# A change to a kernel

A Trainium2 kernel in raw Bass. Each change is traced through the code before it is run; then its result is given, and at the end why.

## The inputs

From the reference program:

~~~python
kernel_name = 'mk_decoder_preln_d1_seqx_r4_f136d1'
~~~

The reference program's inputs, by name, type and shape:

~~~text
x: float32 [4, 512, 256]
ctx_1024: float32 [4, 512, 256]
L0_attn_W_in: float32 [768, 256]
L0_attn_conv_w: float32 [384, 1, 4]
L0_attn_conv_b: float32 [384]
L0_attn_W_g: float32 [768, 384]
L0_attn_b_g: float32 [768]
L0_attn_forget_base: float32 [384]
L0_attn_W_out: float32 [256, 384]
L0_xattn_wq: float32 [256, 256]
L0_xattn_bq: float32 [256]
L0_xattn_wk: float32 [256, 256]
L0_xattn_bk: float32 [256]
L0_xattn_wv: float32 [256, 256]
L0_xattn_bv: float32 [256]
L0_xattn_wo: float32 [256, 256]
L0_xattn_bo: float32 [256]
L0_xattn_pos_bias: float32 [512, 512]
L0_xattn_gamma: float32 [256]
L0_xattn_beta: float32 [256]
L0_xattn_w1: float32 [256, 1024]
L0_xattn_b1: float32 [1024]
L0_xattn_w2: float32 [1024, 256]
L0_xattn_b2: float32 [256]
L0_ffn_wqkv: float32 [2, 256, 1536]
L0_ffn_q_scale: float32 [2, 64]
L0_ffn_k_scale: float32 [2, 64]
L0_ffn_wo: float32 [2, 512, 256]
L0_ffn_ln_g: float32 [2, 256]
L0_ffn_ln_b: float32 [2, 256]
L0_ffn_w1: float32 [2, 256, 1364]
L0_ffn_b1: float32 [2, 1364]
L0_ffn_w2: float32 [2, 682, 256]
L0_ffn_b2: float32 [2, 256]
~~~

## The kernel

This version passes the check below. Parts that the changes do not touch are left out, as marked.

~~~python
from contextlib import ExitStack
import concourse.bass as bass
from concourse import mybir
F32 = mybir.dt.float32
F32R = mybir.dt.float32r
ALU = mybir.AluOpType
ACT = mybir.ActivationFunctionType
AX_X = mybir.AxisListType.X
P = 128
NB, T, D = 4, 512, 256
TT = T // P
NT = NB * TT
KD = D // P
# ... lines 14 to 18 left out
LAYERS, HEADS, DH = 2, 8, 64
INNER = HEADS * DH
KI = INNER // P
# ... lines 22 to 25 left out
WM_PIECE = 356
WM_QUARTER = WM_PIECES * WM_PIECE
WIN_COLS, WG_COLS = KD * 2 * RH, KR * 2 * RH
W1_COLS, W2_COLS = KD * 2 * HID, KH * D
WM_COLS = NB * WM_QUARTER
HFULL = (KH - 1) * P
G_LAST = 64
L_LAST = 64
# ... lines 34 to 39 stand in the diff
BETA_EPS = 1e-6
FAR = 1e30
C_CONVW, C_CONVB, C_BG, C_FB = 0, 12, 15, 21
C_BQ, C_BK, C_BV, C_B1 = 24, 26, 28, 30
NCOL = 38
# ... lines 45 to 48 left out
def build(nc, x, ctx_in, cols_in, rows_in, w_in, w_gate, w_out, wq, wk, wv, wo_x, pos_bias,
          w1_x, w2_x, lcols_in, qk_scale, rope, wqkv, wo_l, wm_l, out):
    with ExitStack() as ctx:
        def sb(name, shape, dt=F32, stack=ctx):
            return stack.enter_context(nc.sbuf_tensor(name, shape, dt))
        def signals(names):
            return [ctx.enter_context(nc.semaphore(n)) for n in names.split()]
        bank = [ctx.enter_context(nc.psum_tensor(f"bank{i}", [P, 512], F32)) for i in range(8)]
        stream = sb("stream", [P, NT, D])
        cols = sb("cols", [P, NCOL])
        ident = sb("ident", [P, P])
        minus_half = sb("minus_half", [P, 2 * HEADS])
        mask = sb("mask", [P, 2 * P])
# ... lines 62 to 69 left out
        inner = sb("inner", [P, NT, D])
        w_stage = sb("w_stage", [P, KD * 3 * INNER])
# ... lines 72 to 74 left out
        wo_sb = sb("wo_sb", [P, KI, D])
# ... lines 76 to 87 left out
        emb = sb("emb", [P, NT, D], stack=st12)
# ... lines 89 to 135 left out
        wqkv_hi = sb("wqkv_hi", [P, KD, 3 * INNER], F32R)
        wqkv_lo = sb("wqkv_lo", [P, KD, 3 * INNER], F32R)
# ... lines 138 to 141 left out
        q_t = sb("q_t", [P, KI, P])
        squares = sb("squares", [P, 2, INNER])
        rot = sb("rot", [P, 4, INNER])
        wm_hi = sb("wm_hi", [P, WM_COLS], F32R)
        wm_lo = sb("wm_lo", [P, WM_COLS], F32R)
        q_tok = sb("q_tok", [P, 2, INNER])
        k_tok = sb("k_tok", [P, 2, INNER])
# ... lines 149 to 152 left out
        v_tok = sb("v_tok", [P, TT, INNER])
# ... lines 154 to 157 left out
        shifted = sb("shifted", [P, TT, P])
        h_t = sb("h_t", [P, KD, T])
        shifts = (shifted, squares[:, 0, :].rearrange("p (t c) -> p t c", c=P))
        st_att = ExitStack()
        rsum_heads = sb("rsum_heads", [P, HEADS, DH], stack=st_att)
# ... lines 163 to 171 stand in the diff
        hidden_lo = sb("hidden_lo", [P, KH - 1, T], F32R)
        (x0_in, xr_in, col_in, w1s_in, wg_in, aft_in, ctx_sem, pos_in, mlp_in) = signals(
            "x0_in xr_in col_in w1s_in wg_in aft_in ctx_sem pos_in mlp_in")
        (pool_ready, fb_step, fb_vec, ready_consts) = signals("pool_ready fb_step fb_vec ready_consts")
# ... lines 176 to 187 left out
        (c_zero, c_tab, c_xs, c_xt, c_xt_out, c_p, c_sq, c_v, c_ss, c_clip, c_rn, c_rq, c_rope, c_add,
         c_kn, c_t, c_kt, c_qt, c_qk, c_tt, c_ex, c_pt, c_pt_out, c_pv, c_ri, c_rb, c_rt, c_rt_out, c_ot_out,
         c_wo, c_res) = signals(
            "c_zero c_tab c_xs c_xt c_xt_out c_p c_sq c_v c_ss c_clip c_rn c_rq c_rope c_add c_kn c_t "
            "c_kt c_qt c_qk c_tt c_ex c_pt c_pt_out c_pv c_ri c_rb c_rt c_rt_out c_ot_out c_wo c_res")
# ... lines 193 to 207 left out
        tiles = lambda b: bass.ts(b, TT) if not isinstance(b, int) else slice(b * TT, (b + 1) * TT)
# ... lines 209 to 212 left out
        def wait_alone(engine, sem, value):
            engine.wait_ge(sem, value)
            if not isinstance(value, int):
                engine.nop(nofuse=True)
        @block.sync
        def _(sp):
# ... lines 219 to 224 left out
            sp.dma_start(stream[:, 2 * TT:NT, :], xv[:, 2 * TT:NT, :]).then_inc(xr_in, 16)
# ... lines 226 to 232 left out
            for i, src in enumerate((wq, wk, wv)):
                sp.dma_start(w_raw[:, i * KD * D:(i + 1) * KD * D], src.rearrange("p k n -> p (k n)"))\
# ... lines 235 to 237 left out
            sp.wait_ge(a_in, 6 * NB)
            sp.dma_start(emb[:, 0:NT - TT, :], cv[:, 0:NT - TT, :]).then_inc(ctx_sem, 16)
            sp.wait_ge(a_full, 6 * NB)
            sp.dma_start(emb[:, NT - TT:NT, :], cv[:, NT - TT:NT, :]).then_inc(ctx_last, 16)
# ... lines 242 to 247 stand in the diff
                sp.dma_start(wo_sb[:, :, :], wo_l[l]).then_inc(wo_in, 16)
            def load_mlp(l, b):
                sp.dma_start(w_stage[:, 0:WM_QUARTER], wm_l[l, :, b * WM_QUARTER:(b + 1) * WM_QUARTER])\
                    .then_inc(wm_in, 16)
            def stack_weights(l):
# ... lines 253 to 255 left out
                for row, src in ((0, hi[0:HLAST + 1, :]), (HLAST + 1, lo[0:FIT, :]), (L_LAST, hi[0:HLAST, :]),
                                 (L_LAST + HLAST, lo[FIT:HLAST, :]), (P - 1, lo[HLAST:HLAST + 1, :])):
                    sp.dma_start(dst[row:row + src.shape[0], :], src).then_inc(w2_stacked, 16)
            def stack_last(m):
                src = last_in[:, :].bitcast(F32)
                sp.wait_ge(d_hi, KH * m + 1)
                sp.dma_start(src[HLAST + 1:L_LAST, :], src[0:FIT, :]).then_inc(d_stacked, 16)
                sp.dma_start(src[L_LAST + HLAST:P - 1, :], src[FIT:HLAST, :]).then_inc(d_stacked, 16)
            def shift(l, b):
                m = l * NB + b
                dst = shifts[b % 2]
                sp.wait_ge(c_res, l * NT + b * TT + TT)
                if b == 1:
                    sp.wait_ge(c_ss, NT * (l + 1))
# ... lines 270 to 298 left out
        def _(pool):
            pool.memset(ident[:, :], 0.0).then_inc(pool_ready, 1)
            pool.memset(minus_half[:, :], -0.5).then_inc(pool_ready, 1)
            pool.memset(raw[:, :, 0:TAPS - 1], 0.0).then_inc(pool_ready, 1)
            pool.memset(mask[:, :], 0.0).then_inc(pool_ready, 1)
            pool.memset(quarter[:, :], 0.25 * (1.0 + BETA_EPS)).then_inc(pool_ready, 1)
            pool.wait_ge(pool_ready, 5)
            pool.affine_select(out=ident[:, :], in_=ident[:, :], compare_op=ALU.not_equal, fill=1.0, base=0,
                               pattern=[[-1, P]], channel_multiplier=1).then_inc(ready_consts, 1)
            pool.affine_select(out=mask[:, :], in_=mask[:, :], compare_op=ALU.is_ge, fill=FAR, base=P,
                               pattern=[[-1, 2 * P]], channel_multiplier=1).then_inc(pool_ready, 1)
            pool.wait_ge(pool_ready, 6)
            pool.affine_select(out=mask[:, :], in_=mask[:, :], compare_op=ALU.is_ge, fill=FAR, base=0,
                               pattern=[[1, 2 * P]], channel_multiplier=-1).then_inc(ready_consts, 1)
            def rstd_of(n):
                wait_alone(pool, n_aggr, 4 * n + 4)
                pool.tensor_scalar(var_eps[:, :], mean_var[:, :, 1], 1.0, LN_EPS, ALU.mult, ALU.add)\
# ... lines 316 to 318 left out
            def round_conv(b):
                for j in range(KR):
# ... lines 321 to 323 left out
                    pool.tensor_scalar(conv_hi[:, j, :], convs[b % 2][:, j, :], 1.0, 0.0, ALU.mult, ALU.add)\
# ... lines 325 to 334 left out
            for k in range(KR):
                raw_k = w_raw[:, WIN_COLS + k * 2 * RH:WIN_COLS + (k + 1) * 2 * RH]
                pool.tensor_scalar(w_gate_hi[:, k, :], raw_k, 1.0, 0.0, ALU.mult, ALU.add).then_inc(wg_hi, 1)
# ... lines 338 to 363 left out
            def add_b2(b):
# ... lines 365 to 367 left out
                pool.tensor_tensor(a_b2[:, :, :], a_tok[:, :, :],
                                   rows[:, R_B2:R_B2 + 1, :].to_broadcast([P, TT, D]), ALU.add).then_inc(b_ab2, 1)
# ... lines 370 to 379 left out
            for i, (hi, lo) in enumerate(pieces):
                pool.tensor_scalar(hi, raw_piece(i, hi), 1.0, 0.0, ALU.mult, ALU.add).then_inc(wx_hi, 1)
# ... lines 382 to 409 left out
            def copy_tile(n, tile, par, batch_done):
                pool.wait_ge(b_res, batch_done)
                if not (isinstance(n, int) and n < 2):
                    wait_alone(pool, c_xt, n - 1)
                pool.tensor_copy(x_tile[:, par, :], inner[:, tile, :]).then_inc(c_xs, 1)
            def rotate(n, par):
                for i, dst in enumerate((q_tok, k_tok)):
                    pool.wait_ge(c_rope, 6 * n + 3 * i + 3)
                    if not (isinstance(n, int) and n < 2):
                        pool.wait_ge(c_t, 2 * n - 2)
                    pool.tensor_tensor(dst[:, par, :], rot[:, 2 * i, :], rot[:, 2 * i + 1, :], ALU.add)\
                        .then_inc(c_add, 1)
            def spread_sums(n):
                pool.wait_ge(c_rt, n)
                wait_alone(pool, c_ri, n + 1)
                pool.tensor_copy(rsum_heads[:, :, :], row_rsum[:, :].unsqueeze(2).to_broadcast([P, HEADS, DH]))\
                    .then_inc(c_rb, 1)
            def rnorm(n, par):
                pool.wait_ge(c_ss, n + 1)
                if not (isinstance(n, int) and n == 0):
# ... lines 430 to 439 left out
            def split_mlp_weights(l, b, piece):
                m = l * NB + b
                src = w_stage[:, piece * WM_PIECE:(piece + 1) * WM_PIECE]
                dst = bass.ds(b * WM_QUARTER + piece * WM_PIECE, WM_PIECE)
                wait_alone(pool, wm_in, 16 * m + 16)
                pool.tensor_copy(wm_hi[:, dst], src).then_inc(wm_copied, 1)
                pool.wait_ge(wm_copied, WM_PIECES * m + piece + 1)
                pool.tensor_tensor(wm_lo[:, dst], src, wm_hi[:, dst].bitcast(F32), ALU.subtract)\
                    .then_inc(wm_split, 1)
            def zero_first(l):
                pool.wait_ge(c_ss, NT * (l + 1))
                pool.memset(shifts[1][0:1, 0, :], 0.0).then_inc(d_zero, 1)
            def last_columns(l):
                pool.wait_ge(wm_split, WM_PIECES * NB * (l + 1))
                for dst, src in ((w1_last_hi, wm_hi), (w1_last_lo, wm_lo)):
                    cols_of = src[:, 0:W1_COLS].bitcast(F32).rearrange("p (k n) -> p k n", k=KD)
                    pool.tensor_copy(dst[:, :, 0:HLAST], cols_of[:, :, HFULL:HID]).then_inc(w1_last, 1)
                    pool.tensor_copy(dst[:, :, G_LAST:G_LAST + HLAST], cols_of[:, :, HID + HFULL:2 * HID])\
                        .then_inc(w1_last, 1)
# ... lines 459 to 469 stand in the diff
                    split_mlp_weights(l, b, w - 1)
            def mlp_rstd(m):
                wait_alone(pool, d_aggr, 4 * m + 4)
                pool.tensor_scalar(var_eps[:, :], mean_var[:, :, 1], 1.0, LN_EPS, ALU.mult, ALU.add)\
# ... lines 474 to 498 left out
            for l in range(LAYERS):
                n0 = l * NT
# ... lines 501 to 511 left out
                if l < LAYERS - 1:
                    for w in range(3):
                        copy_tile(n0 + NT + w, w, w % 2, (l + 1) * NB + 1)
                    for w in range(2):
                        rotate(n0 + NT + w, w)
                        rnorm(n0 + NT + w, w)
            for b in range(NB):
                pool.wait_ge(b_res, NB * LAYERS + b + 1)
                pool.tensor_tensor(stream[:, tiles(b), :], stream[:, tiles(b), :], inner[:, tiles(b), :], ALU.add)\
                    .then_inc(out_sum, 1)
        @block.vector
        def _(dve):
# ... lines 524 to 529 left out
            def norm_apply(n, b, to_inner):
                dve.wait_ge(n_rstd, n + 1)
                for t in range(TT):
# ... lines 533 to 537 left out
                    elif t == TT - 1:
# ... lines 539 to 546 left out
            def conv_taps(b, j):
                dve.wait_ge(a_tap0, 3 * b + j + 1)
                for k in range(1, TAPS):
                    ins = dve.scalar_tensor_tensor(
                        convs[b % 2][:, j, :], raw[:, j, TAPS - 1 - k:TAPS - 1 - k + T],
                        cols[:, C_CONVW + TAPS * j + TAPS - 1 - k:C_CONVW + TAPS * j + TAPS - k],
                        convs[b % 2][:, j, :], ALU.mult, ALU.add)
# ... lines 554 to 567 left out
            def recurrence(b):
# ... lines 569 to 574 left out
                for j in range(KR):
                    dve.wait_ge(a_xs, 3 * b + j + 1)
                    dve.tensor_tensor_scan(scanned[:, j, :], alpha[:, j, :], th_in[:, j, :], 0.0, ALU.mult,
                                           ALU.add).then_inc(a_scan, 1)
# ... lines 579 to 591 left out
            def embed(b, n):
# ... lines 593 to 600 left out
                dve.tensor_tensor(normed[:, :, :], normed[:, :, :], emb[:, tiles(b), :], ALU.add).then_inc(b_emb, 1)
            def keys_values(b):
# ... lines 603 to 610 left out
                for m in range(KD):
                    dve.wait_ge(b_kmax, 4 * b + 2 + m + 1)
                    dve.tensor_scalar(kstat[:, m, 2:3], kstat[:, m, 1:2], cols[:, C_BK + m:C_BK + m + 1], None,
                                      ALU.add).then_inc(b_kbias, 1)
                for m in range(KD):
                    dve.wait_ge(b_full, 6 * b + 2 + m + 1)
                    dve.wait_ge(b_ek, 2 * b + m + 1)
                    dve.scalar_tensor_tensor(ekv[:, m, :], bank[4 + m][:, :], cols[:, C_BV + m:C_BV + m + 1],
                                             ek[:, m, :], ALU.add, ALU.mult).then_inc(b_ekv, 1)
# ... lines 620 to 630 left out
            def lstat(i, s, src, done, of):
                for t in range(TT):
                    dve.wait_ge(done, of + t // 2 + 1)
                    dve.bn_stats(lstats[:, s, t, :], src[:, t, :]).then_inc(l_stats, 1)
# ... lines 635 to 637 left out
            def norm_affine(i, s, src, dst, order, done):
# ... lines 639 to 643 left out
                for t in range(TT):
                    dve.wait_ge(l_mid, 4 * order + t + 1)
                    dve.scalar_tensor_tensor(dst[:, t, :], src[:, t, :], lrstd[:, s, t:t + 1], rows[:, R_BETA, :],
                                             ALU.mult, ALU.add).then_inc(done, 1)
# ... lines 648 to 688 left out
            dve.tensor_tensor(fb_tmp[:, 2, :], fb_tmp[:, 2, :], fb_tmp[:, 0, :], ALU.add).then_inc(fb_vec, 1)
# ... lines 690 to 773 left out
            def tables(l):
                for i in range(4):
                    s = qk_scale_sb[:, l, i // 2, :].unsqueeze(1)
                    sign = (-QK_SCALE, 1.0)[i // 2]
                    src = rope_sb[:, i, :, :]
                    dst = rope_l[:, i, :, :]
                    if i % 2:
                        for lo, other in ((0, DH // 2), (DH // 2, 0)):
                            dve.scalar_tensor_tensor(dst[:, :, lo:lo + DH // 2], src[:, :, lo:lo + DH // 2], sign,
                                                     s[:, :, other:other + DH // 2].to_broadcast([P, TT, DH // 2]),
                                                     ALU.mult, ALU.mult).then_inc(c_tab, 1)
                    else:
                        dve.scalar_tensor_tensor(dst, src, sign, s.to_broadcast([P, TT, DH]), ALU.mult, ALU.mult)\
                            .then_inc(c_tab, 1)
            def rope_products(n, w, i):
                src = bank[i][:, :].rearrange("p (h d) -> p h d", d=DH)
                dve.wait_ge(c_sq, 2 * n + i + 1)
                if not (isinstance(n, int) and n == 0):
                    dve.wait_ge(c_add, 2 * n - 1 + i)
                cos = rope_l[:, 2 * i, w:w + 1, :].to_broadcast([P, HEADS, DH])
                dve.tensor_tensor(rot[:, 2 * i, :].rearrange("p (h d) -> p h d", d=DH), src, cos, ALU.mult)\
                    .then_inc(c_rope, 1)
                rotated = rot[:, 2 * i + 1, :].rearrange("p (h d) -> p h d", d=DH)
                for lo, other in ((0, DH // 2), (DH // 2, 0)):
                    sin = rope_l[:, 2 * i + 1, w:w + 1, lo:lo + DH // 2].to_broadcast([P, HEADS, DH // 2])
                    dve.tensor_tensor(rotated[:, :, lo:lo + DH // 2], src[:, :, other:other + DH // 2], sin,
                                      ALU.mult).then_inc(c_rope, 1)
            def sum_squares(n):
                dve.wait_ge(c_sq, 2 * n + 2)
                dve.wait_ge(c_clip, n)
                dve.tensor_reduce(norms[:, 0, :], squares[:, :, :].rearrange("p i (h d) -> p (i h) d", d=DH), AX_X,
                                  ALU.add).then_inc(c_ss, 1)
            def norm_keys(n, par):
                dve.wait_ge(c_add, 2 * n + 2)
                dve.wait_ge(c_rn, n + 1)
                k = k_tok[:, par, :].rearrange("p (h d) -> p h d", d=DH)
# ... lines 810 to 824 stand in the diff
                dve.wait_ge(c_rb, n)
# ... lines 826 to 832 stand in the diff
                    .then_inc(c_ot_out, 1)
            def att_residual(n, tile):
# ... lines 835 to 859 stand in the diff
                    for i in range(TT):
                        mlp_stats(l * NB, 0, i, 0)
                elif w == 2:
                    mlp_norm(l * NB, 0, 0)
                else:
                    input_low(l * NB)
            def x_low(n, w, src):
                dve.wait_ge(c_xt_out, n + 1)
                columns = slice(w * P, (w + 1) * P)
                dve.tensor_tensor(x_lo[:, :].rearrange("p (c t) -> p c t", t=T + 1)[:, :, columns],
                                  src.rearrange("p (c t) -> p c t", t=P),
                                  x_hi[:, :].bitcast(F32).rearrange("p (c t) -> p c t", t=T + 1)[:, :, columns],
                                  ALU.subtract).then_inc(c_xt_lo, 1)
            def mlp_stats(m, b, t, par):
                dve.wait_ge(landed[par], 32 * (m // 2) + 32)
                for i, src in enumerate((inner[:, b * TT + t, 0:P], shifts[par][:, t, :])):
                    dve.bn_stats(stats[:, t, 6 * i:6 * i + 6], src).then_inc(d_stats, 1)
            def mlp_aggr(m):
                for t in range(TT):
                    wait_alone(dve, d_stats, 8 * m + 2 * t + 2)
                    dve.bn_aggr(mean_var[:, t, :], stats[:, t, :]).then_inc(d_aggr, 1)
            def mlp_norm(m, b, par):
                dve.wait_ge(d_rstd, m + 1)
                dve.wait_ge(d_tp, 2 * m)
                for t in range(TT):
                    for i, src in enumerate((inner[:, b * TT + t, 0:P], shifts[par][:, t, :])):
                        dve.tensor_scalar(normed[:, t, i * P:(i + 1) * P], src, mean_var[:, t, 0:1],
# ... lines 887 to 892 left out
            def split_qkv(l, i):
                for k in range(KD):
                    part = slice(i * INNER, (i + 1) * INNER)
                    dve.wait_ge(wq_hi, 6 * l + 2 * i + k + 1)
                    dve.tensor_tensor(wqkv_lo[:, k, part], w_stage[:, :].rearrange("p (k n) -> p k n", k=KD)[:, k, part],
                                      wqkv_hi[:, k, part].bitcast(F32), ALU.subtract).then_inc(wq_lo, 1)
            def ahead(l, step):
                n0 = l * NT
                if step == 0:
                    tables(l)
                elif step == 1:
                    split_qkv(l, 0)
                elif step == 2:
# ... lines 906 to 908 left out
                elif step == 3:
                    split_qkv(l, 2)
                elif step == 4:
                    dve.wait_ge(c_tab, 6 * l + 6)
                    rope_products(n0, 0, 0)
                elif step == 5:
                    rope_products(n0, 0, 1)
                    sum_squares(n0)
                elif step == 6:
                    norm_keys(n0, 0)
                    rope_products(n0 + 1, 1, 0)
                elif step == 7:
                    rope_products(n0 + 1, 1, 1)
                    sum_squares(n0 + 1)
                else:
                    x_low(n0 + 2, 2, bank[1][:, 0:D])
            def mlp(m, b, l, nxt, par):
# ... lines 926 to 933 left out
                for i, j in enumerate(CHUNKS):
# ... lines 935 to 938 left out
                    dve.scalar_tensor_tensor(hidden[0:r, i % 2, :], up[0:r, :],
                                             lcols[0:r, l, L_B1A + j:L_B1A + j + 1], hidden[0:r, i % 2, :], ALU.add,
# ... lines 941 to 1002 left out
        def _(act):
            def transposed_out(b):
                for c in range(KD):
                    act.wait_ge(a_tp, 2 * b + c + 1)
                    act.activation(t_hi[:, c, :], bank[c][:, :], ACT.Copy).then_inc(a_tp_out, 1)
            def taps(b):
# ... lines 1009 to 1013 left out
                for j in range(KR):
                    src = bank[2 + j % 4]
# ... lines 1016 to 1028 left out
            for half in (1, 0):
                for k in range(KD):
                    part = slice(half * RH, (half + 1) * RH)
                    act.activation(w_in_hi[:, k, part], w_raw[:, 0:WIN_COLS].rearrange("p (k n) -> p k n", k=KD)[:, k, part],
                                   ACT.Copy).then_inc(win_hi, 1)
# ... lines 1034 to 1039 left out
            act.activation(fb_tmp[:, 1, :], fb_tmp[:, 0, :], ACT.Exp, scale=-1.0).then_inc(fb_step, 1)
# ... lines 1041 to 1074 left out
            for t in range(TT):
                act.activation(ew[:, t, :], ew[:, t, :], ACT.Exp, bias=ew_stat[:, t, 1:2]).then_inc(e_exp, 1)
            gates(NB - 1)
            betas(NB - 1)
            def bias_transposed(j):
                act.wait_ge(e_tp, j + 1)
                act.activation(ew_t[:, j, :], bank[6 + j % 2][:, :], ACT.Copy).then_inc(e_tp_out, 1)
            def transposed_emb(b):
                for c in range(KD):
                    act.wait_ge(b_tp, 2 * b + c + 1)
                    act.activation(t_hi[:, c, :], bank[c][:, :], ACT.Copy).then_inc(b_tp_out, 1)
            def exps(b):
                for m in range(KD):
                    act.wait_ge(b_kbias, 2 * b + m + 1)
                    act.activation(ek[:, m, :], bank[2 + m][:, :], ACT.Exp, bias=kstat[:, m, 2:3]).then_inc(b_ek, 1)
                    if m:
                        exp_q(b, 0)
            def exp_q(b, m):
                act.wait_ge(b_full, 6 * b + 4 + m + 1)
                act.activation(eq[:, m, :], bank[m][:, :], ACT.Exp, bias=minus_bq[:, m:m + 1], scale=-1.0)\
                    .then_inc(b_eq, 1)
            def by_token(b):
                for i, dst in enumerate((ek_tok, ek_tok, ekv_tok, ekv_tok)):
                    h = i % 2
                    act.wait_ge(b_tk, 4 * b + i + 1)
                    act.activation(dst[:, 2 * h:2 * h + 2, :],
                                   bank[2 + (2 + i) % 4][:, :].rearrange("p (t d) -> p t d", t=2), ACT.Copy)\
                        .then_inc(b_tk_out, 1)
            def a_transposed(b):
                for c in range(KD):
                    act.wait_ge(b_ta, 2 * b + c + 1)
                    act.activation(a_hi[:, c, :], bank[2 + c][:, :], ACT.Copy).then_inc(b_ta_out, 1)
# ... lines 1107 to 1116 left out
            exps(0)
# ... lines 1118 to 1120 left out
            def mixing(b, norm2):
                exps(b + 1)
# ... lines 1123 to 1133 left out
            def x_transposed(n, w, src):
                act.wait_ge(c_xt, n + 1)
                act.activation(x_hi[:, :].rearrange("p (c t) -> p c t", t=T + 1)[:, :, w * P:(w + 1) * P],
                               src.rearrange("p (c t) -> p c t", t=P), ACT.Copy)\
# ... lines 1138 to 1142 left out
            def values(n, w):
                act.wait_ge(c_p, 3 * n + 3)
                act.activation(v_tok[:, w, :], bank[0][:, :], ACT.Copy).then_inc(c_v, 1)
            def keys(n, w):
                act.wait_ge(c_t, 2 * n + 1)
                act.activation(k_t[:, :, w * P:(w + 1) * P], bank[2][:, :].rearrange("p (c t) -> p c t", t=P),
                               ACT.Copy).then_inc(c_kt, 1)
            def queries(n):
                act.wait_ge(c_t, 2 * n + 2)
                act.activation(q_t[:, :, :], bank[2][:, :].rearrange("p (c t) -> p c t", t=P), ACT.Copy)\
                    .then_inc(c_qt, 1)
# ... lines 1154 to 1208 stand in the diff
                for c in range(KD):
                    act.wait_ge(d_tp, 2 * m + c + 1)
                    act.activation(h_t[:, c, :], bank[c][:, :], ACT.Identity, bias=lcols[:, l, L_B + c:L_B + c + 1],
                                   scale=lcols[:, l, L_G + c:L_G + c + 1]).then_inc(d_tp_out, 1)
            def mlp_rounded(m):
                for c in range(KD):
                    act.wait_ge(d_tp_out, 2 * m + c + 1)
                    act.activation(t_hi[:, c, :], h_t[:, c, :], ACT.Copy).then_inc(d_in_hi, 1)
            def round_qkv(l, i):
                act.wait_ge(wqkv_in, 16 * l + 16)
                for k in range(KD):
                    part = slice(i * INNER, (i + 1) * INNER)
                    act.activation(wqkv_hi[:, k, part], w_stage[:, :].rearrange("p (k n) -> p k n", k=KD)[:, k, part],
                                   ACT.Copy).then_inc(wq_hi, 1)
            def ahead(l, step):
                n0 = l * NT
# ... lines 1225 to 1229 left out
                elif step < 5:
# ... lines 1231 to 1233 left out
                elif step == 5:
                    values(n0, 0)
                    square(n0 + 1, 0)
                    square(n0 + 1, 1)
                    values(n0 + 1, 1)
# ... lines 1239 to 1242 left out
            def mlp(m, l, nxt):
                for i, j in enumerate(CHUNKS):
# ... lines 1245 to 1252 left out
                    act.activation(hi[0:r, :], hidden[0:r, i % 2, :], ACT.Copy).then_inc(d_hi, 1)
# ... lines 1254 to 1258 left out
                elif l < LAYERS - 1:
# ... lines 1260 to 1265 left out
            for l in range(LAYERS):
                n0 = l * NT
# ... lines 1268 to 1272 left out
                for w in range(1, TT):
                    window(n0 + NT - TT + w, w, l, True, w < 3, w < 2, False)
                sums_transposed(n0 + NT - 1)
# ... lines 1276 to 1279 left out
        def _(pe):
            def product(out, terms, first=True, last=True):
                for i, (stationary, moving) in enumerate(terms):
                    ins = pe.matmul(out, stationary, moving, start=(first and i == 0),
                                    stop=(last and i == len(terms) - 1))
                return ins
            def transpose_in(b):
                pe.wait_ge(n_norm, 4 * b + 4)
                for c in range(KD):
                    for t in range(TT):
                        ins = pe.transpose(bank[c][:, t * P:(t + 1) * P], normed[:, t, c * P:(c + 1) * P],
                                           ident[:, :])
# ... lines 1292 to 1389 left out
            def keys_by_token(b):
                for i in range(4):
                    src, h = (ek, ekv)[i // 2], i % 2
# ... lines 1393 to 1422 left out
            def transpose_a(b, last=False):
                pe.wait_ge(a_out, TT * b + TT)
                for c in range(KD):
                    if not last:
                        pe.wait_ge(b_ek, 2 * (b + 1) + c + 1)
                    for t in range(TT):
                        ins = pe.transpose(bank[2 + c][:, t * P:(t + 1) * P], a_tok[:, t, c * P:(c + 1) * P],
                                           ident[:, :])
                    ins.then_inc(b_ta, 1)
            def mlp_up_x(b, nxt):
                pe.wait_ge(b_ta_lo, 2 * b + 2)
                for c in range(KF):
                    if c >= 4:
                        pe.wait_ge(b_relu, KF * b + c - 3)
                    elif nxt and c < 2:
# ... lines 1438 to 1486 left out
            def transpose_x(n, par, dst, free):
# ... lines 1488 to 1490 left out
                for c in range(KD):
                    ins = pe.transpose(dst[:, c * P:(c + 1) * P], x_tile[:, par, c * P:(c + 1) * P], ident[:, :])
                ins.then_inc(c_xt, 1)
            def qkv(n, w, i):
                if i == 0:
                    pe.wait_ge(c_xt_lo, n + 1)
                    pe.wait_ge(c_v, n)
                elif i == 1:
                    pe.wait_ge(c_rope, 6 * n)
                else:
                    pe.wait_ge(c_rope, 6 * n + 3)
                product(bank[i % 2][:, :], [
                    (x[:, k * T + w * P:k * T + (w + 1) * P], m[:, k, i * INNER:(i + 1) * INNER])
                    for k in range(KD)
                    for x, m in ((x_hi, wqkv_hi), (x_hi, wqkv_lo), (x_lo, wqkv_hi))]).then_inc(c_p, 1)
            def transpose_k(n, par, free):
                for sem, v in free:
                    pe.wait_ge(sem, v)
                pe.wait_ge(c_kn, n + 1)
                for c in range(KI):
                    ins = pe.transpose(bank[2][:, c * P:(c + 1) * P], k_tok[:, par, c * P:(c + 1) * P], ident[:, :])
                ins.then_inc(c_t, 1)
            def transpose_q(n, par):
                pe.wait_ge(c_kt, n + 1)
                pe.wait_ge(c_rq, n + 1)
# ... lines 1516 to 1601 stand in the diff
                    for t in range(TT):
                        ins = pe.transpose(bank[c][:, t * P:(t + 1) * P], normed[:, t, c * P:(c + 1) * P],
                                           ident[:, :])
                    ins.then_inc(d_tp, 1)
# ... lines 1606 to 1608 left out
            def mlp_up(m, i):
# ... lines 1610 to 1616 left out
                for g, c0 in enumerate((HID, 0)):
                    if i == 2:
                        pe.wait_ge(d_full, KH * m + 1)
                    elif i > 2:
# ... lines 1621 to 1642 left out
            def ahead(l, step):
                n0 = l * NT
# ... lines 1645 to 1647 left out
                elif step <= 6:
# ... lines 1649 to 1653 left out
                    qkv(n0 + w, w, i)
# ... lines 1655 to 1658 left out
            def mlp(m, l, nxt):
                also = not nxt and l < LAYERS - 1
                for j in range(KH):
                    if j == 1:
                        pe.wait_ge(c_res, NT * (l + 1))
# ... lines 1664 to 1685 left out
            for l in range(LAYERS):
                n0 = l * NT
# ... lines 1688 to 1692 left out
                    pe.wait_ge(b_res, NB * (l + 1))
                window(n0, 0, l, False, True, True, True)
                with pe.Fori(0, NB - 1) as b:
                    for w in range(1, TT + 1):
# ... lines 1697 to 1705 stand in the diff
                pe.wait_ge(c_pt_out, 4 * NT * (l + 1))
                with pe.Fori(0, NB - 1) as b:
                    mlp(l * NB + b, l, True)
                mlp(l * NB + NB - 1, l, False)
# ... lines 1710 to 1714 left out
def kernel(**inputs):
# ... lines 1716 to 1736 left out
    half = np.arange(0, DH, 2, dtype=f32)
    pos = np.arange(T, dtype=f32)
    inv_freq = (f32(1.0) / f32(10000.0) ** (half / f32(DH))).astype(f32)
    freqs = pos[:, None] * inv_freq[None, :]
    freqs = np.concatenate([freqs, freqs], axis=-1)
    base = (half + f32(0.4 * DH)) / f32(1.4 * DH)
# ... lines 1743 to 1774 left out
~~~

## The check

Each version is built for the chip and then run in the instruction-level simulator with its race detector on. The run must end, and the outputs must be finite and agree with the reference within bounds. A version can fail by a data race, a semaphore race, a deadlock, NaN or inf, wrong values, a read of memory that it has not written, or a refusal by the build. The simulator fills memory that was never written with NaN and refuses most reads of bytes that still belong to an earlier tile.

## Change 1, to the kernel above

~~~diff
--- before.py
+++ after.py
@@ -34,6 +34,7 @@
 FIT = L_LAST - HLAST - 1
 CHUNKS = (KH - 1,) + tuple(range(KH - 1))
 W1_GROUPS = 2 * KH - 1
+SCORES = (6, 4)
 BAND = 64
 QK_SCALE = 8.0
 LN_EPS = 1e-5
@@ -163,9 +164,11 @@
         rsum_t = sb("rsum_t", [P, INNER], stack=st_att)
         o_t = sb("o_t", [P, KI, P], stack=st_att)
         k_t = sb("k_t", [P, KI, T], stack=st_att)
-        scores = sb("scores", [P, 2, 2, 2 * P], stack=st_att)
-        probs = sb("probs", [P, 2, 2, 2 * P], stack=st_att)
+        probs = sb("probs", [P, KI, 2, 2 * P], stack=st_att)
         probs_t = sb("probs_t", [P, 2, 4, P], stack=st_att)
+        probs_t_far = w_stage[:, 2 * KD * INNER:4 * KD * INNER // 2 + 2 * 4 * P].rearrange(
+            "p (i c t) -> p i c t", i=2, t=P)
+        probs_ts = [(probs_t, probs_t_far)[i // 2][:, i % 2, :, :] for i in range(KI)]
         st_att.close()
         hidden = sb("hidden", [P, 2, T])
         hidden_hi = sb("hidden_hi", [P, KH - 1, T], F32R)
@@ -242,6 +245,8 @@
             sp.wait_ge(a_xs0, 3 * NB)
             sp.dma_start(w_2[:, :, :], w2_x).then_inc(mlp_in, 16)
             def load_att(l):
+                if l:
+                    sp.wait_ge(c_pv, l * NT)
                 sp.dma_start(w_stage[:, :], wqkv[l].rearrange("p k n -> p (k n)")).then_inc(wqkv_in, 16)
                 if l:
                     sp.wait_ge(c_wo, l * NT)
@@ -459,11 +464,11 @@
             def window(n, t, w, l, b, two, three):
                 if three:
                     copy_tile(n + 3, t + 3, (w + 3) % 2, l * NB + b + 1 if w == 0 else l * NB + b + 2)
+                spread_sums(n)
                 if two:
                     rotate(n + 2, w % 2)
                 elif w == 2:
                     mlp_rstd(l * NB)
-                spread_sums(n)
                 if two:
                     rnorm(n + 2, w % 2)
                 if w:
@@ -810,15 +815,11 @@
                 dve.tensor_tensor(k, k, norms[:, 2, HEADS:2 * HEADS].unsqueeze(2).to_broadcast([P, HEADS, DH]),
                                   ALU.mult).then_inc(c_kn, 1)
             def masked(n, w, i, first=False):
-                u = 4 * n + i
                 nk = 2 * P if w else P
-                if not (isinstance(u, int) and u < 2):
-                    dve.wait_ge(c_ex, 2 * u - 2)
                 wait_alone(dve, c_qk, 2 * n + i // 2 + 1)
                 for e in range(2):
-                    dve.tensor_tensor_reduce(scores[:, i % 2, e, 0:nk],
-                                             bank[6 + e][:, (i % 2) * 2 * P:(i % 2) * 2 * P + nk],
-                                             mask[:, 2 * P - nk:2 * P], 1.0, FAR, ALU.add, ALU.min,
+                    logits = bank[SCORES[i // 2] + e][:, (i % 2) * 2 * P:(i % 2) * 2 * P + nk]
+                    dve.tensor_tensor_reduce(logits, logits, mask[:, 2 * P - nk:2 * P], 1.0, FAR, ALU.add, ALU.min,
                                              row_min[:, w % 2, 2 * i + e:2 * i + e + 1]).then_inc(c_tt, 1)
             def invert_sums(n, w):
                 dve.wait_ge(c_ex, 8 * n + 8)
@@ -826,7 +827,7 @@
                 dve.reciprocal(row_rsum[:, :], row_sum[:, w % 2, :]).then_inc(c_ri, 1)
             def normalise(n):
                 dve.wait_ge(c_rt_out, n + 1)
-                dve.wait_ge(c_pv, 2 * n + 2)
+                dve.wait_ge(c_pv, n + 1)
                 if not (isinstance(n, int) and n == 0):
                     dve.wait_ge(c_wo, n)
                 dve.tensor_tensor(o_t[:, :, :].rearrange("p c t -> p (c t)"), bank[3][:, :], rsum_t[:, :], ALU.mult)\
@@ -835,25 +836,21 @@
                 dve.wait_ge(c_wo, n + 1)
                 dve.tensor_tensor(inner[:, tile, :], inner[:, tile, :], bank[2][:, 0:D], ALU.add).then_inc(c_res, 1)
             def window(n, t, w, l, prev, one, two, three):
-                masked(n, w, 0)
-                masked(n, w, 1)
-                if two:
-                    rope_products(n + 2, (w + 2) % TT, 0)
-                elif w == 2:
-                    mlp_aggr(l * NB)
+                for i in range(KI):
+                    masked(n, w, i)
                 if prev:
                     normalise(n - 1)
                 if one:
                     norm_keys(n + 1, (w + 1) % 2)
-                masked(n, w, 2)
-                masked(n, w, 3)
+                invert_sums(n, w)
+                if two:
+                    rope_products(n + 2, (w + 2) % TT, 0)
+                    rope_products(n + 2, (w + 2) % TT, 1)
+                    sum_squares(n + 2)
+                elif w == 2:
+                    mlp_aggr(l * NB)
                 if prev:
                     att_residual(n - 1, t - 1)
-                if two:
-                    rope_products(n + 2, (w + 2) % TT, 1)
-                invert_sums(n, w)
-                if two:
-                    sum_squares(n + 2)
                 if three:
                     x_low(n + 3, (w + 3) % TT, bank[1][:, 0:D])
                 elif w == 1:
@@ -1154,55 +1151,53 @@
             def exps(n, w, i):
                 u = 4 * n + i
                 nk = 2 * P if w else P
-                act.wait_ge(c_tt, 2 * u + 2)
-                if not (isinstance(n, int) and n == 0 and i < 2):
-                    act.wait_ge(c_pt, u - 1)
+                act.wait_ge(c_tt, 8 * n + 4 * (i // 2) + 4)
+                if not (isinstance(n, int) and n == 0):
+                    act.wait_ge(c_pt, u - KI + 1)
                 for e in range(2):
                     h = 2 * i + e
-                    act.activation(probs[:, i % 2, e, 0:nk], scores[:, i % 2, e, 0:nk], ACT.Exp,
+                    logits = bank[SCORES[i // 2] + e][:, (i % 2) * 2 * P:(i % 2) * 2 * P + nk]
+                    act.activation(probs[:, i, e, 0:nk], logits, ACT.Exp,
                                    bias=row_min[:, w % 2, h:h + 1], scale=-1.0,
                                    accum_out=row_sum[:, w % 2, h:h + 1]).then_inc(c_ex, 1)
             def probs_transposed(n, w, i):
                 u = 4 * n + i
+                src = bank[SCORES[i // 2] + i % 2][:, :].rearrange("p (c t) -> p c t", t=P)
                 act.wait_ge(c_pt, u + 1)
-                if not (isinstance(n, int) and n == 0 and i < 2):
-                    act.wait_ge(c_pv, 2 * n + i // 2)
+                if not (isinstance(n, int) and n == 0):
+                    act.wait_ge(c_pv, n)
                 if w:
-                    act.activation(probs_t[:, i % 2, :, :], bank[4 + i % 2][:, :].rearrange("p (c t) -> p c t", t=P),
-                                   ACT.Copy).then_inc(c_pt_out, 1)
+                    act.activation(probs_ts[i], src, ACT.Copy).then_inc(c_pt_out, 1)
                 else:
-                    act.activation(probs_t[:, i % 2, 0:4:2, :],
-                                   bank[4 + i % 2][:, :].rearrange("p (c t) -> p c t", t=P)[:, 0:4:2, :],
-                                   ACT.Copy).then_inc(c_pt_out, 1)
+                    act.activation(probs_ts[i][:, 0:4:2, :], src[:, 0:4:2, :], ACT.Copy).then_inc(c_pt_out, 1)
             def sums_transposed(n):
                 act.wait_ge(c_rt, n + 1)
                 act.wait_ge(c_ot_out, n)
                 act.activation(rsum_t[:, :], bank[2][:, :], ACT.Copy).then_inc(c_rt_out, 1)
             def window(n, w, l, prev, one, two, three):
+                exps(n, w, 0)
+                exps(n, w, 1)
                 if prev:
                     sums_transposed(n - 1)
+                exps(n, w, 2)
+                exps(n, w, 3)
                 if two:
                     square(n + 2, 0)
-                exps(n, w, 0)
-                exps(n, w, 1)
-                if two:
                     square(n + 2, 1)
-                probs_transposed(n, w, 0)
-                probs_transposed(n, w, 1)
-                exps(n, w, 2)
                 if one:
                     keys(n + 1, (w + 1) % TT)
                 else:
                     mlp_scaled(l * NB, l)
-                exps(n, w, 3)
+                probs_transposed(n, w, 0)
                 if one:
                     queries(n + 1)
+                probs_transposed(n, w, 1)
+                probs_transposed(n, w, 2)
+                probs_transposed(n, w, 3)
+                if two:
+                    values(n + 2, (w + 2) % TT)
                 if three:
                     x_transposed(n + 3, (w + 3) % TT, bank[1][:, 0:D])
-                probs_transposed(n, w, 2)
-                if two:
-                    values(n + 2, (w + 2) % TT)
-                probs_transposed(n, w, 3)
                 if not one:
                     mlp_rounded(l * NB)
             def mlp_scaled(m, l):
@@ -1516,86 +1511,80 @@
                 for c in range(KI):
                     ins = pe.transpose(bank[2][:, c * P:(c + 1) * P], q_tok[:, par, c * P:(c + 1) * P], ident[:, :])
                 ins.then_inc(c_t, 1)
-            def score_pairs(n, w, g):
-                if g == 0:
-                    pe.wait_ge(c_qt, n + 1)
-                if not (isinstance(n, int) and n == 0 and g == 0):
-                    pe.wait_ge(c_tt, 8 * n + 4 * g)
+            def score_pairs(n, w):
+                pe.wait_ge(c_qt, n + 1)
                 k0 = max(w - 1, 0) * P
                 nk = (w + 1) * P - k0
-                for i in (2 * g, 2 * g + 1):
+                for i in range(KI):
+                    if i % 2 == 0 and not (isinstance(n, int) and n == 0):
+                        pe.wait_ge(c_pt_out, 4 * n - 2 + i)
                     for e in range(2):
                         half = slice(e * DH, (e + 1) * DH)
-                        ins = pe.matmul(bank[6 + e][:, (i % 2) * 2 * P:(i % 2) * 2 * P + nk], q_t[half, i, :],
-                                        k_t[half, i, k0:(w + 1) * P], start=True, stop=True)
-                ins.then_inc(c_qk, 1)
+                        ins = pe.matmul(bank[SCORES[i // 2] + e][:, (i % 2) * 2 * P:(i % 2) * 2 * P + nk],
+                                        q_t[half, i, :], k_t[half, i, k0:(w + 1) * P], start=True, stop=True)
+                    if i % 2:
+                        ins.then_inc(c_qk, 1)
             def transpose_probs(n, w, i):
-                u = 4 * n + i
-                pe.wait_ge(c_ex, 2 * u + 2)
-                if not (isinstance(n, int) and n == 0 and i < 2):
-                    pe.wait_ge(c_pt_out, u - 1)
+                pe.wait_ge(c_ex, 8 * n + 4 * (i // 2) + 4)
                 for e in range(2):
                     for k in range(2 if w else 1):
-                        ins = pe.transpose(bank[4 + i % 2][:, (2 * e + k) * P:(2 * e + k + 1) * P],
-                                           probs[:, i % 2, e, k * P:(k + 1) * P], ident[:, :])
+                        ins = pe.transpose(bank[SCORES[i // 2] + i % 2][:, (2 * e + k) * P:(2 * e + k + 1) * P],
+                                           probs[:, i, e, k * P:(k + 1) * P], ident[:, :])
                 ins.then_inc(c_pt, 1)
-            def weigh_values(n, w, g):
-                pe.wait_ge(c_pt_out, 4 * n + 2 * g + 2)
-                if g == 0:
-                    pe.wait_ge(c_v, n + 1)
-                    pe.wait_ge(c_ot_out, n)
+            def weigh_values(n, w):
+                pe.wait_ge(c_pt_out, 4 * n + 4)
+                pe.wait_ge(c_v, n + 1)
+                pe.wait_ge(c_ot_out, n)
                 nk = 2 if w else 1
-                for i in (2 * g, 2 * g + 1):
+                for i in range(KI):
                     for k in range(nk):
                         for e in range(2):
                             h = 2 * i + e
                             ins = pe.matmul(bank[3][e * DH:(e + 1) * DH, i * P:(i + 1) * P],
                                             v_tok[:, w - nk + 1 + k, h * DH:(h + 1) * DH],
-                                            probs_t[:, i % 2, 2 * e + k, :], start=(k == 0), stop=(k == nk - 1))
+                                            probs_ts[i][:, 2 * e + k, :], start=(k == 0), stop=(k == nk - 1))
                 ins.then_inc(c_pv, 1)
-            def transpose_sums(n, last=False):
+            def transpose_sums(n):
                 pe.wait_ge(c_rb, n + 1)
-                if not last:
-                    pe.wait_ge(c_qt, n + 2)
+                if not (isinstance(n, int) and n == 0):
+                    pe.wait_ge(c_res, n)
                 for i in range(KI):
                     ins = pe.transpose(bank[2][:, i * P:(i + 1) * P],
                                        rsum_heads[:, 2 * i:2 * i + 2, :].rearrange("p e d -> p (e d)"), ident[:, :])
                 ins.then_inc(c_rt, 1)
-            def project_o(n):
+            def project_o(n, last=False):
                 pe.wait_ge(c_ot_out, n + 1)
+                if not last:
+                    pe.wait_ge(c_qt, n + 2)
                 for k in range(KI):
                     ins = pe.matmul(bank[2][:, 0:D], o_t[:, k, :], wo_sb[:, k, :], start=(k == 0), stop=(k == KI - 1))
                 ins.then_inc(c_wo, 1)
             def window(n, w, l, prev, one, two, three):
-                score_pairs(n, w, 0)
+                score_pairs(n, w)
                 if prev:
                     transpose_sums(n - 1)
+                    weigh_values(n - 1, (w - 1) % TT)
                 if two:
                     qkv(n + 2, (w + 2) % TT, 0)
-                if prev:
-                    weigh_values(n - 1, (w - 1) % TT, 1)
-                score_pairs(n, w, 1)
-                if two:
                     qkv(n + 2, (w + 2) % TT, 1)
-                transpose_probs(n, w, 0)
-                transpose_probs(n, w, 1)
-                if prev:
-                    project_o(n - 1)
-                weigh_values(n, w, 0)
                 if one:
-                    transpose_k(n + 1, (w + 1) % 2, [(c_res, n)] if prev else [])
+                    transpose_k(n + 1, (w + 1) % 2, [(c_rt_out, n)] if prev else [])
                 else:
                     pe.wait_ge(c_v, NT * (l + 1))
                     pe.wait_ge(c_rope, 6 * NT * (l + 1))
                     transpose_mlp(l * NB)
-                if two:
-                    qkv(n + 2, (w + 2) % TT, 2)
+                transpose_probs(n, w, 0)
+                transpose_probs(n, w, 1)
                 if one:
                     transpose_q(n + 1, (w + 1) % 2)
                 transpose_probs(n, w, 2)
+                transpose_probs(n, w, 3)
+                if two:
+                    qkv(n + 2, (w + 2) % TT, 2)
                 if three:
                     transpose_x(n + 3, (w + 3) % 2, bank[1][:, 0:D], [(c_rope, 6 * (n + 2) + 6)])
-                transpose_probs(n, w, 3)
+                if prev:
+                    project_o(n - 1)
             def transpose_mlp(m):
                 pe.wait_ge(d_norm, 8 * m + 8)
                 for c in range(KD):
@@ -1697,9 +1686,9 @@
                         window(n0 + b * TT + w, w % TT, l, True, True, True, True)
                 for w in range(1, TT):
                     window(n0 + NT - TT + w, w, l, True, w < 3, w < 2, False)
-                transpose_sums(n0 + NT - 1, True)
-                weigh_values(n0 + NT - 1, TT - 1, 1)
-                project_o(n0 + NT - 1)
+                transpose_sums(n0 + NT - 1)
+                weigh_values(n0 + NT - 1, TT - 1)
+                project_o(n0 + NT - 1, True)
                 pe.wait_ge(wm_split, WM_PIECES * NB * (l + 1))
                 pe.wait_ge(w1_last, 4 * (l + 1))
                 pe.wait_ge(w2_stacked, 80 * (l + 1))
~~~

### Trace

1. The diff, hunk by hunk.
- `SCORES = (6, 4)`: score pairs 0,1 use banks 6,7 and pairs 2,3 use banks 4,5.
- Buffers: `scores` goes, `probs` becomes `[P, KI, 2, 2*P]`, and `probs_t_far` is a view of `w_stage`.
- `load_att`: adds a `c_pv` wait before the `w_stage` DMA.
- Pool window: `spread_sums` moves before `rotate`.
- DVE `masked`: works in place in PSUM and loses its `c_ex` wait. `normalise` waits `c_pv` at n+1. The window is reordered.
- ACT: `exps` reads PSUM, `probs_transposed` reads the score banks, and the window is reordered.
- PE: `score_pairs`, `transpose_probs` and `weigh_values` are merged. `transpose_sums` waits `c_res`, `project_o` waits `c_qt`, `transpose_k` waits `c_rt_out`, and `project_o` moves to the window's end.
- Tail: one `weigh_values`, then `project_o(..., True)`.

2. Space. The old `scores` plus `probs` hold 1024 + 1024 floats per partition; the new `probs` holds 4·2·256 = 2048. `probs_t` keeps its offset, so nothing grows. `probs_t_far` spans 2·2·512 = 2048 to 2048 + 1024 = 3072, and `w_stage` has 2·3·512 = 3072 columns. The view fits exactly.

3. Does `load_mlp` overwrite `probs_t_far`? It writes `0:WM_QUARTER`. `WM_PIECES` is in a left-out line. The windows with w = 1..3 call `split_mlp_weights(l, b, w - 1)`, which gives 3 pieces of 356, or 1068 columns, below 2048. On that count the regions are disjoint. The full reload in `load_att(1)` waits `c_pv` ≥ 16. `weigh_values` now increments once per n, so 16 means that all layer-0 readers are done. The next wait, `c_wo` ≥ 16, already needed those products, so no new cycle arises.

4. Layer 0's `split_qkv(0, 2)` reads columns up to 3072 on DVE. The first far write, `probs_transposed(0, 0, 2)`, follows `c_pt`, then `c_ex`, then `c_tt` from `masked`, which is behind `split_qkv` on DVE. The read is before the write.

5. Score banks, n = 5. PE writes banks 6,7 after `c_pt_out` ≥ 18, which is tiles 0,1 of n = 4 read out. It writes banks 4,5 after 20. `masked(0)` waits `c_qk` ≥ 11, incremented after i = 1, so PE has left banks 6,7. `exps(0)` waits `c_tt` ≥ 44, when all four reductions of the pair are done. `transpose_probs(0)` waits `c_ex` ≥ 44, when all four exps have left banks 6,7. Pair 2,3 uses 48 for both. The removed `c_ex` wait in `masked` guarded `scores`, which is gone. The reduction has one PSUM input and a 4-byte PSUM output, both legal for VectorE.

6. `probs[:, i]` is rewritten after `c_pt` ≥ 4n+i-3, the transpose of the same i in n-1. `probs_ts[i]` is rewritten after `c_pv` ≥ n. `o_t` still has `c_wo` ≥ n. Each reuse has its reader counted.

7. `v_tok`: `values(n+2)` writes slot (w+2)%4, which `weigh_values(n-1)` reads as w-2. The write waits `c_p` ≥ 3(n+2)+3 from `qkv(n+2, ., 2)`, issued after `weigh_values(n-1)` on PE. The Trainium skill (TensorE: Matmul & The Clock Gate) states that matmuls start and complete in program order, so that increment covers the read.

8. Deadlock question: DVE's `att_residual(n-1)` needs `c_wo` ≥ n from the end of PE's window. Before it PE needs `c_rope` up to 6(n+2)+6, and DVE issues both `rope_products` before `att_residual`. `spread_sums(n)` needs `c_rt` ≥ n, raised early by `transpose_sums(n-1)`, and `c_ri` ≥ n+1 from `invert_sums(n)`, which needs only the exps. `keys(n+1)` needs `transpose_k`, which needs `c_rt_out` ≥ n, and `sums_transposed` precedes `keys` on ACT. No cycle appears in the printed lines.

9. Bank 2 in PE's window n: `transpose_sums(n-1)`, `transpose_k(n+1)`, `transpose_q(n+1)`, then `project_o(n-1)`. The first waits `c_res` ≥ n-1, so the earlier residual read is over. The second waits `c_rt_out` ≥ n. The third waits `c_kt` ≥ n+2. The fourth must wait until ACT's `queries(n+1)` has read bank 2.

10. Does `pe.wait_ge(c_qt, n + 2)` in `project_o` do that? The argument is n-1, so the value waited for is n+1. `queries(0)` raises `c_qt` to 1, so `queries(n)` gives n+1 and `queries(n+1)` gives n+2. The wait is met by the previous window's queries, which `score_pairs(n)` has already waited for. The same number suited the old `transpose_sums`, placed before `transpose_q(n+1)`; after the move it is one short.

11. Does another wait cover it? Take n = 14 (w = 2, one true, two and three false), where no left-out PE helper stands between. After `transpose_q(15, 1)` PE runs `transpose_probs(14, 2, 2)` and `(14, 2, 3)`, both needing `c_ex` ≥ 120. ACT issues all four `exps(14)` before `keys(15)`, `probs_transposed(.., 0)` and `queries(15)`. `project_o(13)` then needs `c_ot_out` ≥ 14 and `c_qt` ≥ 15. `normalise(13)` needs `c_rt_out` ≥ 14, `c_pv` ≥ 14 and `c_wo` ≥ 13; all precede `queries(15)`, which makes `c_qt` 16. Nothing orders `queries(15)` reading `bank[2][:, :]` before the matmul into `bank[2][:, 0:D]`.

12. A middle trip, n = 5: `project_o(4)` waits `c_qt` ≥ 6, and `queries(6)` raises it to 7. `qkv(7, ., 2)` adds `c_rope` ≥ 45, which rests on squares that ACT issues before `queries(6)`. `transpose_x` has three left-out lines, but n = 14 does not use them. At n = 0, `prev` is false; n = 1 is the first exposed window.

13. The effect is a PE write against an ACT read in the same bank, quadrants and columns 0..255. The Trainium skill's PSUM page says that such accesses at once raise `PSUM_COLLISION` and need a semaphore by bank × quadrant. Two transposes may usually delay PE past the read, but that delay is no ordering.

14. Remaining tail: `transpose_sums(n0+15)` waits `c_res` ≥ n0+15, and the last `project_o` follows `c_ot_out` ≥ n0+16, hence `c_rt_out`. No query follows there, so `last=True` is sound.

15. Weighing. Space, `w_stage` reuse, score banks and progress hold on the printed lines. The one fault is the `c_qt` count in the moved `project_o`, unordered against `queries(n+1)` on bank 2 from window 1 onward. The forecast is a data race on PSUM bank 2.

Verdict before the run: it fails with a data race (chance of passing: 6 in 100).

### Result

The version failed with a data race.

~~~text
PsumBankConflict: PSUM bank conflict (core 0): PE WRITE(bank2) and the earlier Activation READ(bank2) both use PSUM bank 2, partitions 0-31, and nothing orders them: the earlier instruction is Activation instruction #241 and engine PE is only synchronized with Activation instructions through #239.
Prior Instruction I-4234 : ACT Activation wait:S[c_t]>=R[Activation_tmp_4231] out=[dt.float32@q_t_set:[[512, 128], [1, 512]]] in=[dt.float32@bank2_set:[[512, 128], [1, 512]], 0, 1, 0] func=ActivationFunctionType.Copy  update:S[c_qt]++1
Current Instruction I-6849 :  PE Matmult wait:S[c_qt]>=R[PE_tmp_6731] out=[dt.float32@bank2_set:[[512, 128], [1, 256]]] in=[dt.float32@wo_sb_set:[[1024, 128], [1, 256]], dt.float32@o_t_set:[[512, 128], [1, 128]]] start_tensor_calc=True stop_tensor_calc=False tile_size=(128, 128) tile_position=(0, 0) 
~~~

## Trying a fix

Step 10 found it: the ACT read of bank2 that increments c_qt is queries(n+1), and the Matmult waiting on c_qt is project_o(n-1). Its argument needs n + 3. Window 15 has no next queries, so it must skip the wait through `not one`.

~~~diff
--- before.py
+++ after.py
@@ -1556,5 +1556,5 @@
                 pe.wait_ge(c_ot_out, n + 1)
                 if not last:
-                    pe.wait_ge(c_qt, n + 2)
+                    pe.wait_ge(c_qt, n + 3)
                 for k in range(KI):
                     ins = pe.matmul(bank[2][:, 0:D], o_t[:, k, :], wo_sb[:, k, :], start=(k == 0), stop=(k == KI - 1))
@@ -1585,5 +1585,5 @@
                     transpose_x(n + 3, (w + 3) % 2, bank[1][:, 0:D], [(c_rope, 6 * (n + 2) + 6)])
                 if prev:
-                    project_o(n - 1)
+                    project_o(n - 1, not one)
             def transpose_mlp(m):
                 pe.wait_ge(d_norm, 8 * m + 8)
~~~

With `one` true, the matmul waits for c_qt at n+2, raised after queries(n+1) reads bank 2; its transpose_q precedes project_o, so no cycle arises. With `one` false, score_pairs(n) already waited for the last queries, and n + 3 would have hung. A second fault may hide in the reordered windows or in unprinted waits around the score banks and w_stage, but the printed counts agree. Chance of passing: 82 in 100.

The patched version passed the check.

The run confirms the two edited lines together: the simulator reports no further conflict or deadlock, though the patched version was not run on a chip. The patch cures the fault by adding the missing order. It gives up only the overlap of `project_o(n - 1)` with the read in `queries(n + 1)`. The raised count and `not one` were not tested apart.

## Why change 1 failed

Before the change, `project_o(n - 1)` stood ahead of `transpose_q(n + 1, ...)`, and `transpose_k(n + 1, ...)` waited for `c_res`, so bank 2 held no newer queries while the projection used it.

The deciding rule is the PSUM page of the Trainium skill: guard by bank × quadrant, since a PE write beside a ScalarE read raises `PSUM_COLLISION` and spoils the read. The outputs can be wrong on hardware when the two overlap.

The trace in hindsight. Steps 10 and 11 decided it, and both hold.

Step 1 is false in saying that `transpose_probs` is merged: it still runs once for each `i`, and its banks, its waits and the `probs` slot it reads change, while `score_pairs` and `weigh_values` lose their argument `g`. The verdict does not rest on it.

Step 8 is false in "which needs only the exps": `invert_sums(n)` also holds `dve.wait_ge(c_rb, n)`. `spread_sums(n - 1)` meets it, so the absence of a cycle stands.

Step 3 leans on the left-out `WM_PIECES` and step 12 on left-out lines of `transpose_x`; neither carries the verdict. The register waits in the message fit the loop windows, the first being n = 1; the exact window is not printed. The patched version keeps the score banks, `probs_t_far` and the window order, which settles those doubts for the checker only.

To carry over. When a helper with a counted wait moves past another writer of the same PSUM bank, recount the wait with the caller's argument: unless another wait already gives the order, it must be at least the count after the last reader now in front, and the count that suited the old place may fall short.
